# # Rework of the last two units' drain: final token mix and attention output split into halves over idle PSUM banks, with the final add moved to VectorE

A Trainium2 kernel in raw Bass, reviewed for correctness before it was run.

## The reference

~~~python
import numpy as np
import jax
import jax.numpy as jnp
def _softmax(x, axis=-1):
    return jax.nn.softmax(x, axis=axis)
def _gelu(x):
    return jax.nn.gelu(x, approximate=True)
def _silu(x):
    return jax.nn.silu(x)
def _sigmoid(x):
    return jax.nn.sigmoid(x)
def _layernorm(x, axis=-1, eps=1e-05):
    m = jnp.mean(x, axis=axis, keepdims=True)
    v = jnp.var(x, axis=axis, keepdims=True)
    return (x - m) / jnp.sqrt(v + eps)
def _scatter_add(tgt, idx, src, axis=0):
    return tgt.at[idx].add(src)
def _segment_sum(src, seg, n):
    return jax.ops.segment_sum(src, seg, n)
kernel_name = 'mk_prb_d1_jaxref_r8_5249ec'
def setup_inputs(seed: int=0):
    np.random.seed(seed)
    _w = jnp.asarray
    def _L0_attn_setup():
        import jax, jax.numpy as jnp
        import numpy as np
        N_EMBD = 128
        BLOCK_SIZE = 256
        ATTN_SPAN = 32
        LN_EPS = 1e-05
        def _band_mask(T, span, dtype):
            ones = jnp.ones((T, T), dtype=dtype)
            return jnp.tril(ones, 0) * (1.0 - jnp.tril(ones, -span))
        def _layer_norm(h, w, b):
            mu = jnp.mean(h, axis=-1, keepdims=True)
            var = jnp.var(h, axis=-1, keepdims=True)
            return (h - mu) * jax.lax.rsqrt(var + LN_EPS) * w + b
        key = jax.random.key(seed)
        k_x, k_w, k_b, k_lw = jax.random.split(key, 4)
        B, T, C = (4, BLOCK_SIZE, N_EMBD)
        x = jax.random.normal(k_x, (B, T, C), dtype=jnp.float32)
        lim = 1.0 / np.sqrt(C)
        W_qkv = jax.random.uniform(k_w, (C, 3 * C), minval=-lim, maxval=lim, dtype=jnp.float32)
        b_qkv = jax.random.uniform(k_b, (3 * C,), minval=-lim, maxval=lim, dtype=jnp.float32)
        ln_w = jnp.ones((C,), dtype=jnp.float32)
        ln_b = jnp.zeros((C,), dtype=jnp.float32)
        return {'x': x, 'W_qkv': W_qkv, 'b_qkv': b_qkv, 'ln_w': ln_w, 'ln_b': ln_b}
    _L0_attn_in = _L0_attn_setup()
    def _L0_ffn_setup():
        import jax, jax.numpy as jnp
        import numpy as np
        INT4_QMAX = 7.0
        def simulate_quantize_int4(w):
            scale = jnp.max(jnp.abs(w)) / INT4_QMAX
            q = jnp.clip(jnp.round(w / scale), -8.0, 7.0)
            return q * scale
        key = jax.random.key(seed)
        k_x, k_w, k_bias, k_a, k_b = jax.random.split(key, 5)
        d_in, features, rank = (128, 128, 16)
        x = jax.random.normal(k_x, (4, 1024, d_in), dtype=jnp.float32)
        kernel = jax.random.normal(k_w, (d_in, features), dtype=jnp.float32)
        bias = jax.random.normal(k_bias, (features,), dtype=jnp.float32)
        a = jax.random.normal(k_a, (d_in, rank), dtype=jnp.float32) * (1.0 / np.sqrt(d_in))
        b = jax.random.normal(k_b, (rank, features), dtype=jnp.float32) * 0.01
        return {'x': x, 'kernel': kernel, 'bias': bias, 'a': a, 'b': b}
    _L0_ffn_in = _L0_ffn_setup()
    _d = {'L0_attn_x': _L0_attn_in['x'], 'L0_attn_W_qkv': _L0_attn_in['W_qkv'], 'L0_attn_b_qkv': _L0_attn_in['b_qkv'], 'L0_attn_ln_w': _L0_attn_in['ln_w'], 'L0_attn_ln_b': _L0_attn_in['ln_b'], 'L0_ffn_kernel': _L0_ffn_in['kernel'], 'L0_ffn_bias': _L0_ffn_in['bias'], 'L0_ffn_a': _L0_ffn_in['a'], 'L0_ffn_b': _L0_ffn_in['b']}
    _x0 = _d['L0_attn_x']
    _d['L0_attn_x'] = jax.random.normal(jax.random.fold_in(jax.random.key(seed), 1), (4, 1024, 128), dtype=_x0.dtype)
    del _x0
    return _d
def reference(L0_attn_x, L0_attn_W_qkv, L0_attn_b_qkv, L0_attn_ln_w, L0_attn_ln_b, L0_ffn_kernel, L0_ffn_bias, L0_ffn_a, L0_ffn_b):
    def _L0_attn_ref(x, W_qkv, b_qkv, ln_w, ln_b):
        import jax, jax.numpy as jnp
        import numpy as np
        N_EMBD = 128
        BLOCK_SIZE = 256
        ATTN_SPAN = 32
        LN_EPS = 1e-05
        def _band_mask(T, span, dtype):
            ones = jnp.ones((T, T), dtype=dtype)
            return jnp.tril(ones, 0) * (1.0 - jnp.tril(ones, -span))
        def _layer_norm(h, w, b):
            mu = jnp.mean(h, axis=-1, keepdims=True)
            var = jnp.var(h, axis=-1, keepdims=True)
            return (h - mu) * jax.lax.rsqrt(var + LN_EPS) * w + b
        B, T, C = x.shape
        qkv = x @ W_qkv + b_qkv
        q, k, v = jnp.split(qkv, 3, axis=-1)
        scale = np.sqrt(C * ATTN_SPAN).astype(np.float32)
        scores = jnp.einsum('bid,bjd->bij', q, k) / scale
        scores = scores * _band_mask(T, ATTN_SPAN, x.dtype)[None, :, :]
        out = jnp.einsum('bij,bjd->bid', scores, v)
        return _layer_norm(out, ln_w, ln_b)
    def _L0_ffn_ref(x, kernel, bias, a, b):
        import jax, jax.numpy as jnp
        import numpy as np
        INT4_QMAX = 7.0
        def simulate_quantize_int4(w):
            scale = jnp.max(jnp.abs(w)) / INT4_QMAX
            q = jnp.clip(jnp.round(w / scale), -8.0, 7.0)
            return q * scale
        w = simulate_quantize_int4(kernel)
        y = jnp.einsum('bsd,df->bsf', x, w) + bias
        lora = jnp.einsum('bsr,rf->bsf', jnp.einsum('bsd,dr->bsr', x, a), b)
        return y + lora
    x = L0_attn_x
    xn = _layernorm(x, axis=-1)
    x = x + _L0_attn_ref(xn, L0_attn_W_qkv, L0_attn_b_qkv, L0_attn_ln_w, L0_attn_ln_b) + _L0_ffn_ref(xn, L0_ffn_kernel, L0_ffn_bias, L0_ffn_a, L0_ffn_b)
    return x
_drawn_inputs = setup_inputs
def setup_inputs(seed=0):
    import zlib
    import numpy as np
    out = dict(_drawn_inputs(seed))
    spreads = {'L0_attn_ln_w': (1.0, 0.6), 'L0_attn_ln_b': (0.0, 0.8)}
    factors = {'L0_attn_b_qkv': 4.042, 'L0_ffn_a': 8.0, 'L0_ffn_b': 8.0}
    for name, (base, spread) in spreads.items():
        noise = np.random.default_rng([zlib.crc32(name.encode()), seed]).standard_normal(out[name].shape)
        drawn = base * np.exp(spread * noise) if base else spread * noise
        out[name] = jnp.asarray(drawn.astype(out[name].dtype))
    for name, factor in factors.items():
        out[name] = (out[name] * factor).astype(out[name].dtype)
    return out
~~~

## The kernel before

This version passed the check below.

~~~python
import concourse.bass as bass
from concourse import mybir
from contextlib import ExitStack
F32 = mybir.dt.float32
I32 = mybir.dt.int32
ALU = mybir.AluOpType
ACT = mybir.ActivationFunctionType
AX = mybir.AxisListType
def band_block_kernel(nc, x, w_qkv, b_qkv, ln_w, ln_b, w_ffn, bias_ffn, lora_a, lora_b, out):
    C = 128
    B, T, _ = x.shape
    TILES = 4
    UTOK = TILES * C
    HALFU = TILES // 2
    HEAD = 3
    UNITS = T // UTOK
    SPAN = 32
    REACH = C + SPAN
    HALF = C // 2
    RANK = lora_a.shape[1]
    EPS = 1e-5
    SCORE_SCALE = 1.0 / float(C * SPAN) ** 0.5
    QMAX = 7.0
    ROUND = 12582912.0
    TOP12 = -4096
    WARM = (10, 0, 0)
    assert UNITS == 2 and x.shape[2] == C
    x_v = x.rearrange("b (u k p) c -> b u p k c", u=UNITS, p=C)
    out_v = out.rearrange("b (u k p) c -> b u p k c", u=UNITS, p=C)
    with ExitStack() as ctx:
        def sb(name, shape, dt=F32):
            return ctx.enter_context(nc.sbuf_tensor(name, shape, dt))
        def pb(name, shape=(128, 512)):
            return ctx.enter_context(nc.psum_tensor(name, list(shape), F32))
        def sem(name):
            return ctx.enter_context(nc.semaphore(name))
        wqkv_sb = sb("wqkv_sb", [C, 3 * C])
        bqkv_row = sb("bqkv_row", [1, 3 * C])
        bias_rows = sb("bias_rows", [2, C])
        wf_raw = sb("wf_raw", [C, C])
        a_sb = sb("a_sb", [C, RANK])
        b_sb = sb("b_sb", [RANK, C])
        lnw_b = sb("lnw_b", [C, C])
        ident = sb("ident", [C, C])
        centre = sb("centre", [C, C])
        ones = sb("ones", [C, C])
        inv_rows = sb("inv_rows", [2, C])
        mask = sb("mask", [C, REACH])
        minus_half = sb("minus_half", [C, TILES])
        eps_col = sb("eps_col", [C, TILES])
        qkvT = sb("qkvT", [C, 3 * C])
        warm_out = sb("warm_out", [C, 1])
        g_sb = sb("g_sb", [C, C])
        wv_sb = sb("wv_sb", [C, C])
        aT_sb = sb("aT_sb", [RANK, C])
        wf_sb = sb("wf_sb", [C, C])
        small = sb("small", [C, 12])
        amax, gmax, q0, e7a, e7, scale, rscale, nrscale, sc_hi, sc_lo = (small[:, n:n + 1] for n in range(10))
        dmax = sb("dmax", [C, C])
        quo = sb("quo", [C, C])
        quo_hi = sb("quo_hi", [C, C])
        quo_lo = sb("quo_lo", [C, C])
        res = sb("res", [C, 4, C])
        quo2 = sb("quo2", [C, C])
        qint = sb("qint", [C, C])
        qclip = sb("qclip", [C, C])
        wq4 = sb("wq4", [C, C])
        x_sb = sb("x_sb", [C, B * UNITS * TILES, C])
        stats = [sb(f"stats{h}", [C, TILES, 6]) for h in range(2)]
        meanvar = [sb(f"meanvar{h}", [C, TILES, 2]) for h in range(2)]
        vareps = [sb(f"vareps{h}", [C, TILES]) for h in range(2)]
        rstd = [sb(f"rstd{h}", [C, TILES]) for h in range(2)]
        mr = [sb(f"mr{h}", [C, TILES]) for h in range(2)]
        shift = [sb(f"shift{h}", [C, TILES]) for h in range(2)]
        xt = [sb(f"xt{h}", [C, TILES, C]) for h in range(2)]
        xt_carry = sb("xt_carry", [C, C])
        xtT = [sb(f"xtT{h}", [C, UTOK]) for h in range(2)]
        zT = [sb(f"zT{h}", [C, UTOK]) for h in range(2)]
        sm = [sb(f"sm{h}", [C, TILES, REACH]) for h in range(2)]
        sxT = [sb(f"sxT{h}", [C, UTOK]) for h in range(2)]
        sq_junk = sb("sq_junk", [C, TILES, C])
        ssq = [sb(f"ssq{h}", [C, TILES]) for h in range(2)]
        vareps2 = [sb(f"vareps2{h}", [C, TILES]) for h in range(2)]
        rstd2 = [sb(f"rstd2{h}", [C, TILES]) for h in range(2)]
        att = [sb(f"att{h}", [C, TILES, C]) for h in range(2)]
        xy = [sb(f"xy{h}", [C, TILES, C]) for h in range(2)]
        res_out = [sb(f"res_out{h}", [C, TILES, C]) for h in range(2)]
        w_ps = pb("w_ps")
        xT_ps = pb("xT_ps")
        z_ps = pb("z_ps")
        s_ps = [pb(f"s_ps{n}") for n in range(2)]
        sx_ps = pb("sx_ps")
        o_ps = [pb("o_ps"), w_ps]
        y_ps = pb("y_ps")
        wqkv_in, bqkv_in, biasf_in, lnb_in, wf_in, a_in, b_in, lnw_in = (
            sem(n) for n in ("wqkv_in", "bqkv_in", "biasf_in", "lnb_in", "wf_in", "a_in", "b_in", "lnw_in"))
        x_first_in = sem("x_first_in")
        x_in = [sem(f"x_in{h}") for h in range(2)]
        stored = [sem(f"stored{h}") for h in range(2)]
        ones_set = sem("ones_set")
        ident_set = sem("ident_set")
        centre_set = sem("centre_set")
        mask_set = sem("mask_set")
        pool_chain = sem("pool_chain")
        s_ps_zeroed = sem("s_ps_zeroed")
        qkvT_done = sem("qkvT_done")
        qkvT_ready = sem("qkvT_ready")
        aT_done = sem("aT_done")
        aT_ready = sem("aT_ready")
        g_done = sem("g_done")
        g_ready = sem("g_ready")
        wv_done = sem("wv_done")
        wv_ready = sem("wv_ready")
        dmax_ready = sem("dmax_ready")
        gmax_done = sem("gmax_done")
        dve_chain = sem("dve_chain")
        wq4_ready = sem("wq4_ready")
        wf_done = sem("wf_done")
        wf_ready = sem("wf_ready")
        bn_done = sem("bn_done")
        stats_ready = sem("stats_ready")
        vareps_chain = sem("vareps_chain")
        rstd_ready = sem("rstd_ready")
        shift_chain = sem("shift_chain")
        shift_ready = sem("shift_ready")
        xt_head_ready = sem("xt_head_ready")
        xt_tail_ready = sem("xt_tail_ready")
        carry_ready = sem("carry_ready")
        xT_done = sem("xT_done")
        xtT_ready = sem("xtT_ready")
        z_done = sem("z_done")
        zT_ready = sem("zT_ready")
        s_done = sem("s_done")
        sm_ready = sem("sm_ready")
        sx_done = sem("sx_done")
        sxT_ready = sem("sxT_ready")
        o_done = sem("o_done")
        ssq_ready = sem("ssq_ready")
        rstd2_chain = sem("rstd2_chain")
        rstd2_ready = sem("rstd2_ready")
        att_ready = sem("att_ready")
        y_done = sem("y_done")
        xy_ready = sem("xy_ready")
        res_ready = [sem(f"res_ready{h}") for h in range(2)]
        def unit_of_x(i, h, k, count=1):
            first = (2 * i + h) * TILES + k
            if isinstance(first, int):
                return x_sb[:, first:first + count, :]
            return x_sb[:, bass.ds(first, count), :]
        block = ctx.enter_context(nc.Block())
        @block.sync
        def _(sp):
            for h in range(UNITS):
                sp.sem_inc(stored[h], 16)
            sp.dma_start(x_sb[:, 0:HALFU, :], x_v[0, 0, :, 0:HALFU, :]).then_inc(x_first_in, 16)
            sp.dma_start(x_sb[:, HALFU:TILES, :], x_v[0, 0, :, HALFU:TILES, :]).then_inc(x_in[0], 16)
            sp.dma_start(bqkv_row[:, :], b_qkv.rearrange("(a n) -> a n", a=1)).then_inc(bqkv_in, 16)
            sp.dma_start(x_sb[:, TILES:2 * TILES, :], x_v[0, 1]).then_inc(x_in[1], 16)
            sp.dma_start(a_sb[:, :], lora_a).then_inc(a_in, 16)
            sp.wait_ge(x_in[0], 16)
            sp.dma_start(x_sb[:, 2 * TILES:3 * TILES, :], x_v[1, 0]).then_inc(x_in[0], 16)
            sp.dma_start(b_sb[:, :], lora_b).then_inc(b_in, 16)
            sp.dma_start(bias_rows[0:1, :], bias_ffn.rearrange("(a n) -> a n", a=1)).then_inc(biasf_in, 16)
            sp.dma_start(bias_rows[1:2, :], ln_b.rearrange("(a n) -> a n", a=1)).then_inc(lnb_in, 16)
            sp.wait_ge(x_in[1], 16)
            sp.dma_start(x_sb[:, 3 * TILES:4 * TILES, :], x_v[1, 1]).then_inc(x_in[1], 16)
            sp.dma_start(lnw_b[:, :], ln_w.rearrange("(a n) -> a n", a=1).to_broadcast([C, C])).then_inc(lnw_in, 16)
            with sp.Fori(2, B) as i:
                for h in range(UNITS):
                    sp.wait_ge(x_in[h], 16 * i)
                    sp.dma_start(x_sb[:, bass.ds((2 * i + h) * TILES, TILES), :], x_v[i, h]).then_inc(x_in[h], 16)
            with sp.Fori(0, B) as i:
                for h in range(UNITS):
                    sp.wait_ge(res_ready[h], i + 1)
                    sp.dma_start(out_v[i, h], res_out[h][:, :, :]).then_inc(stored[h], 16)
            for h in range(UNITS):
                sp.wait_ge(stored[h], 16 * (B + 1))
        @block.gpsimd
        def _(pool):
            nc.gpsimd.memset(ones[:, :], 1.0).then_inc(ones_set, 1)
            nc.gpsimd.memset(centre[:, :], -1.0 / C)
            nc.gpsimd.memset(inv_rows[:, :], 1.0 / C)
            nc.gpsimd.memset(ident[:, :], 0.0)
            nc.gpsimd.memset(minus_half[:, :], -0.5)
            nc.gpsimd.memset(eps_col[:, :], EPS)
            nc.gpsimd.memset(mask[:, :], 1.0).then_inc(pool_chain, 1)
            pool.wait_ge(pool_chain, 1)
            nc.gpsimd.affine_select(out=centre[:, :], in_=centre[:, :], compare_op=ALU.not_equal,
                                    fill=1.0 - 1.0 / C, base=0, pattern=[[-1, C]],
                                    channel_multiplier=1).then_inc(centre_set, 1)
            nc.gpsimd.affine_select(out=ident[:, :], in_=ident[:, :], compare_op=ALU.not_equal, fill=1.0,
                                    base=0, pattern=[[-1, C]], channel_multiplier=1).then_inc(ident_set, 1)
            nc.gpsimd.affine_select(out=mask[:, :], in_=mask[:, :], compare_op=ALU.is_ge, fill=0.0,
                                    base=0, pattern=[[1, REACH]], channel_multiplier=-1).then_inc(pool_chain, 1)
            pool.wait_ge(pool_chain, 2)
            nc.gpsimd.affine_select(out=mask[:, :], in_=mask[:, :], compare_op=ALU.is_ge, fill=0.0,
                                    base=SPAN - 1, pattern=[[-1, REACH]],
                                    channel_multiplier=1).then_inc(mask_set, 1)
            def inverse_deviation(i, h):
                u = 2 * i + h
                pool.wait_ge(stats_ready, u + 1)
                if not isinstance(u, int) or u >= 2:
                    pool.wait_ge(xt_head_ready, u - 1)
                nc.gpsimd.tensor_tensor(vareps[h][:, :], meanvar[h][:, :, 1], eps_col[:, :],
                                        ALU.add).then_inc(vareps_chain, 1)
                pool.wait_ge(vareps_chain, u + 1)
                nc.gpsimd.tensor_tensor(rstd[h][:, :], vareps[h][:, :], minus_half[:, :],
                                        ALU.pow).then_inc(rstd_ready, 1)
            def second_norm(i, h):
                u = 2 * i + h
                pool.wait_ge(ssq_ready, u + 1)
                nc.gpsimd.tensor_tensor(vareps2[h][:, :], ssq[h][:, :], eps_col[:, :],
                                        ALU.add).then_inc(rstd2_chain, 1)
                pool.wait_ge(rstd2_chain, u + 1)
                nc.gpsimd.tensor_tensor(rstd2[h][:, :], vareps2[h][:, :], minus_half[:, :],
                                        ALU.pow).then_inc(rstd2_ready, 1)
            def finish(i, h):
                u = 2 * i + h
                pool.wait_ge(att_ready, u + 1)
                pool.wait_ge(xy_ready, u + 1)
                pool.wait_ge(stored[h], 16 * (i + 1))
                nc.gpsimd.tensor_tensor(res_out[h][:, :, :], att[h][:, :, :], xy[h][:, :, :],
                                        ALU.add).then_inc(res_ready[h], 1)
            for u in range(3):
                inverse_deviation(u // 2, u % 2)
            with pool.Fori(0, B - 2) as i:
                for h in range(UNITS):
                    inverse_deviation(*((i + 1, 1), (i + 2, 0))[h])
                    second_norm(i, h)
                    finish(i, h)
            for u in range(2 * (B - 2), 2 * B):
                if u == 2 * (B - 2):
                    inverse_deviation(B - 1, 1)
                second_norm(u // 2, u % 2)
                finish(u // 2, u % 2)
        @block.scalar
        def _(act):
            act.dma_start(wqkv_sb[:, :], w_qkv).then_inc(wqkv_in, 16)
            act.dma_start(wf_raw[:, :], w_ffn).then_inc(wf_in, 16)
            act.wait_ge(ones_set, 1)
            nc.scalar.activation(warm_out[:, :], ones[:, 0:1], ACT.Square)
            def evacuate_xT(i, h):
                act.wait_ge(xT_done, 2 * i + h + 1)
                nc.scalar.activation(xtT[h][:, :], xT_ps[:, :], ACT.Copy).then_inc(xtT_ready, 1)
            def evacuate_z(i, h):
                act.wait_ge(z_done, 2 * i + h + 1)
                nc.scalar.activation(zT[h][:, :], z_ps[:, :], ACT.Copy).then_inc(zT_ready, 1)
            def evacuate_sx(i, h):
                act.wait_ge(sx_done, 2 * i + h + 1)
                nc.scalar.activation(sxT[h][:, :], sx_ps[:, :], ACT.Copy).then_inc(sxT_ready, 1)
            def square_sums(i, h):
                act.wait_ge(o_done, 2 * i + h + 1)
                for k in range(TILES):
                    last = nc.scalar.activation(sq_junk[:, k, :], o_ps[h][:, k * C:(k + 1) * C], ACT.Square,
                                                scale=float(C) ** -0.5,
                                                accum_out=ssq[h][:, k:k + 1])
                last.then_inc(ssq_ready, 1)
            def keep_carry(i):
                act.wait_ge(xt_tail_ready, 2 * i + 1)
                if not isinstance(i, int) or i > 0:
                    act.wait_ge(sx_done, 2 * i)
                nc.scalar.activation(xt_carry[:, :], xt[0][:, TILES - 1, :], ACT.Copy).then_inc(carry_ready, 1)
            def normalise(i, h, k, head=HEAD):
                if k == 0:
                    act.wait_ge(shift_ready, 2 * i + h + 1)
                ins = nc.scalar.activation(xt[h][:, k:k + 1, :], unit_of_x(i, h, k), ACT.Identity,
                                           scale=rstd[h][:, k:k + 1], bias=shift[h][:, k:k + 1])
                if k == head - 1:
                    ins.then_inc(xt_head_ready, 1)
            act.wait_ge(qkvT_done, 1)
            nc.scalar.activation(qkvT[:, :], w_ps[:, 0:3 * C], ACT.Copy).then_inc(qkvT_ready, 1)
            for k in range(HALFU):
                normalise(0, 0, k, HALFU)
            act.wait_ge(g_done, 1)
            nc.scalar.activation(g_sb[:, :], z_ps[:, 0:C], ACT.Copy, scale=SCORE_SCALE).then_inc(g_ready, 1)
            evacuate_xT(0, 0)
            act.wait_ge(aT_done, 1)
            nc.scalar.activation(aT_sb[:, :], y_ps[0:RANK, 0:C], ACT.Copy).then_inc(aT_ready, 1)
            act.wait_ge(wv_done, 1)
            nc.scalar.activation(wv_sb[:, :], o_ps[0][:, 0:C], ACT.Copy).then_inc(wv_ready, 1)
            keep_carry(0)
            evacuate_z(0, 0)
            def step(i, h, following, second):
                if following:
                    evacuate_xT(*following)
                evacuate_sx(i, h)
                if second:
                    normalise(*second, 0)
                if following:
                    evacuate_z(*following)
                if second:
                    normalise(*second, 1)
                square_sums(i, h)
                if second:
                    normalise(*second, 2)
                if h and following:
                    keep_carry(i + 1)
            for k in range(HEAD):
                normalise(0, 1, k)
            evacuate_xT(0, 1)
            evacuate_sx(0, 0)
            normalise(1, 0, 0)
            evacuate_z(0, 1)
            normalise(1, 0, 1)
            square_sums(0, 0)
            act.wait_ge(wf_done, 1)
            nc.scalar.activation(wf_sb[:, :], w_ps[:, 0:C], ACT.Copy).then_inc(wf_ready, 1)
            normalise(1, 0, 2)
            with act.Fori(0, B - 2) as i:
                step(i, 1, (i + 1, 0), (i + 1, 1))
                step(i + 1, 0, (i + 1, 1), (i + 2, 0))
            step(B - 2, 1, (B - 1, 0), (B - 1, 1))
            step(B - 1, 0, (B - 1, 1), None)
            step(B - 1, 1, None, None)
        @block.vector
        def _(dve):
            def link(count, ins):
                ins.then_inc(dve_chain, 1)
                dve.wait_ge(dve_chain, count)
            def moments(i, h):
                dve.wait_ge(x_in[h], 16 * (i + 1))
                for k in range(TILES):
                    last = nc.vector.bn_stats(stats[h][:, k, :], unit_of_x(i, h, k))
                last.then_inc(bn_done, 1)
            def aggregate(h):
                for k in range(TILES):
                    last = nc.vector.bn_aggr(meanvar[h][:, k, :], stats[h][:, k, :])
                last.then_inc(stats_ready, 1)
            def make_shift(i, h):
                u = 2 * i + h
                dve.wait_ge(rstd_ready, u + 1)
                nc.vector.scalar_tensor_tensor(mr[h][:, :], meanvar[h][:, :, 0], -1.0, rstd[h][:, :],
                                               ALU.mult, ALU.mult).then_inc(shift_chain, 1)
                dve.wait_ge(shift_chain, u + 1)
                nc.vector.tensor_scalar(shift[h][:, :], mr[h][:, :], 1.0, None, ALU.add).then_inc(shift_ready, 1)
            def normalise(i, h, head=HEAD):
                u = 2 * i + h
                if not isinstance(u, int) or u >= 2:
                    dve.wait_ge(sx_done, u - 1)
                    if h == 0:
                        dve.wait_ge(carry_ready, i)
                dve.wait_ge(shift_ready, u + 1)
                for k in range(head, TILES):
                    last = nc.vector.tensor_scalar(xt[h][:, k:k + 1, :], unit_of_x(i, h, k), rstd[h][:, k:k + 1],
                                                   shift[h][:, k:k + 1], ALU.mult, ALU.add)
                last.then_inc(xt_tail_ready, 1)
            def mask_scores(i, h, n):
                dve.wait_ge(s_done, 2 * (2 * i + h) + n + 1)
                nc.vector.tensor_tensor(
                    sm[h][:, 2 * n:2 * n + 2, :],
                    s_ps[n][:, 0:2 * REACH].rearrange("p (k r) -> p k r", k=2),
                    mask[:, :].unsqueeze(1).to_broadcast([C, 2, REACH]), ALU.mult).then_inc(sm_ready, 1)
            def add_residual(i, h):
                dve.wait_ge(y_done, 2 * i + h + 1)
                nc.vector.tensor_tensor(xy[h][:, :, :], y_ps[:, :].rearrange("p (k c) -> p k c", k=TILES),
                                        unit_of_x(i, h, 0, TILES), ALU.add).then_inc(xy_ready, 1)
            def second_norm(i, h):
                dve.wait_ge(rstd2_ready, 2 * i + h + 1)
                for k in range(TILES):
                    last = nc.vector.scalar_tensor_tensor(att[h][:, k, :], o_ps[h][:, k * C:(k + 1) * C],
                                                          rstd2[h][:, k:k + 1], lnw_b[:, :], ALU.mult, ALU.mult)
                last.then_inc(att_ready, 1)
            nc.vector.memset(s_ps[0][:, :], 0.0)
            nc.vector.memset(s_ps[1][:, :], 0.0).then_inc(s_ps_zeroed, 1)
            dve.wait_ge(x_first_in, 16)
            for k in range(TILES):
                if k == HALFU:
                    dve.wait_ge(x_in[0], 16)
                last = nc.vector.bn_stats(stats[0][:, k, :], x_sb[:, k, :])
            last.then_inc(bn_done, 1)
            dve.wait_ge(bn_done, 1)
            aggregate(0)
            dve.wait_ge(wf_in, 16)
            link(1, nc.vector.tensor_reduce(amax, wf_raw[:, :], AX.X, ALU.max, apply_absolute_value=True))
            dve.wait_ge(ident_set, 1)
            nc.vector.tensor_scalar(dmax[:, :], ident[:, :], amax, None, ALU.mult).then_inc(dmax_ready, 1)
            moments(0, 1)
            make_shift(0, 0)
            normalise(0, 0, HALFU)
            dve.wait_ge(bn_done, 2)
            aggregate(1)
            dve.wait_ge(gmax_done, 1)
            link(2, nc.vector.tensor_reduce(gmax, sx_ps[:, 0:C], AX.X, ALU.max))
            link(3, nc.vector.tensor_scalar(q0, gmax, 1.0 / QMAX, None, ALU.mult))
            link(4, nc.vector.scalar_tensor_tensor(e7a, q0, -(QMAX + 1.0), gmax, ALU.mult, ALU.add))
            link(5, nc.vector.tensor_tensor(e7, e7a, q0, ALU.add))
            link(6, nc.vector.scalar_tensor_tensor(scale, e7, 1.0 / QMAX, q0, ALU.mult, ALU.add))
            link(7, nc.vector.reciprocal(rscale, scale))
            nc.vector.tensor_scalar(nrscale, rscale, -1.0, None, ALU.mult)
            link(8, nc.vector.tensor_scalar(sc_hi.bitcast(I32), scale.bitcast(I32), TOP12, None, ALU.bitwise_and))
            nc.vector.tensor_tensor(sc_lo, scale, sc_hi, ALU.subtract)
            link(9, nc.vector.tensor_scalar(quo[:, :], wf_raw[:, :], rscale, None, ALU.mult))
            make_shift(0, 1)
            normalise(0, 1)
            moments(1, 0)
            dve.wait_ge(bn_done, 3)
            aggregate(0)
            dve.wait_ge(mask_set, 1)
            for n in range(2):
                mask_scores(0, 0, n)
            link(10, nc.vector.tensor_scalar(quo_hi[:, :].bitcast(I32), quo[:, :].bitcast(I32), TOP12, None,
                                             ALU.bitwise_and))
            nc.vector.scalar_tensor_tensor(res[:, 0, :], quo_hi[:, :], sc_hi, wf_raw[:, :], ALU.mult, ALU.subtract)
            link(11, nc.vector.tensor_tensor(quo_lo[:, :], quo[:, :], quo_hi[:, :], ALU.subtract))
            link(12, nc.vector.scalar_tensor_tensor(res[:, 1, :], quo_hi[:, :], sc_lo, res[:, 0, :], ALU.mult, ALU.add))
            link(13, nc.vector.scalar_tensor_tensor(res[:, 2, :], quo_lo[:, :], sc_hi, res[:, 1, :], ALU.mult, ALU.add))
            link(14, nc.vector.scalar_tensor_tensor(res[:, 3, :], quo_lo[:, :], sc_lo, res[:, 2, :], ALU.mult, ALU.add))
            link(15, nc.vector.scalar_tensor_tensor(quo2[:, :], res[:, 3, :], nrscale, quo[:, :], ALU.mult, ALU.add))
            make_shift(1, 0)
            link(16, nc.vector.tensor_scalar(qint[:, :], quo2[:, :], ROUND, ROUND, ALU.add, ALU.subtract))
            link(17, nc.vector.tensor_scalar(qclip[:, :], qint[:, :], QMAX, -QMAX - 1.0, ALU.min, ALU.max))
            nc.vector.tensor_scalar(wq4[:, :], qclip[:, :], scale, None, ALU.mult).then_inc(wq4_ready, 1)
            def step(i, h, following, second, third):
                if third:
                    moments(*third)
                    dve.wait_ge(bn_done, 2 * third[0] + third[1] + 1)
                if second:
                    normalise(*second)
                if third:
                    aggregate(third[1])
                if following:
                    for n in range(2):
                        mask_scores(*following, n)
                if third:
                    make_shift(*third)
                add_residual(i, h)
                second_norm(i, h)
            dve.wait_ge(lnw_in, 16)
            with dve.Fori(0, B - 2) as i:
                step(i, 0, (i, 1), (i + 1, 0), (i + 1, 1))
                step(i, 1, (i + 1, 0), (i + 1, 1), (i + 2, 0))
            step(B - 2, 0, (B - 2, 1), (B - 1, 0), (B - 1, 1))
            step(B - 2, 1, (B - 1, 0), (B - 1, 1), None)
            step(B - 1, 0, (B - 1, 1), None, None)
            step(B - 1, 1, None, None, None)
        @block.tensor
        def _(pe):
            def used(counter, u):
                if not isinstance(u, int) or u > 0:
                    pe.wait_ge(counter, u)
            def transpose_unit(i, h):
                u = 2 * i + h
                pe.wait_ge(xt_head_ready, u + 1)
                pe.wait_ge(xt_tail_ready, u + 1)
                used(xtT_ready, u)
                for k in range(TILES):
                    last = nc.tensor.transpose(xT_ps[:, k * C:(k + 1) * C], xt[h][:, k, :], ident[:, :])
                last.then_inc(xT_done, 1)
            def project_z(i, h):
                u = 2 * i + h
                pe.wait_ge(xtT_ready, u + 1)
                used(zT_ready, u)
                nc.tensor.matmul(z_ps[:, :], g_sb[:, :], xtT[h][:, :], start=True, stop=True).then_inc(z_done, 1)
            def scores(i, h):
                u = 2 * i + h
                pe.wait_ge(zT_ready, u + 1)
                for n in range(2):
                    used(sm_ready, 2 * u - 1 + n)
                    for k in (2 * n, 2 * n + 1):
                        for a in range(2):
                            key = k * C + a * HALF
                            queries = min(HALF + SPAN, UTOK - key)
                            col = (k - 2 * n) * REACH + a * HALF
                            last = nc.tensor.matmul(s_ps[n][a * HALF:(a + 1) * HALF, col:col + queries],
                                                    xtT[h][:, key:key + HALF], zT[h][:, key:key + queries],
                                                    start=True, stop=True)
                    if n == 1 and h == 1:
                        last = nc.tensor.matmul(s_ps[1][HALF:C, REACH + C:2 * REACH], xtT[0][:, UTOK - HALF:UTOK],
                                                zT[1][:, 0:SPAN], start=True, stop=True)
                    last.then_inc(s_done, 1)
            def mix_tokens(i, h):
                u = 2 * i + h
                pe.wait_ge(sm_ready, 2 * u + 2)
                used(sxT_ready, u)
                if h:
                    pe.wait_ge(carry_ready, i + 1)
                for k in range(TILES):
                    queries = min(REACH, UTOK - k * C)
                    last = nc.tensor.matmul(sx_ps[:, k * C:k * C + queries], xt[h][:, k, :], sm[h][:, k, 0:queries],
                                            start=(k == 0), stop=(k == TILES - 1 and not h), skip_group_check=True)
                if h:
                    last = nc.tensor.matmul(sx_ps[:, 0:SPAN], xt_carry[:, :], sm[h][:, TILES - 1, C:REACH],
                                            start=False, stop=True, skip_group_check=True)
                last.then_inc(sx_done, 1)
            def attention_out(i, h):
                u = 2 * i + h
                pe.wait_ge(sxT_ready, u + 1)
                used(att_ready, u - 1)
                for k in range(TILES):
                    last = nc.tensor.matmul(o_ps[h][:, k * C:(k + 1) * C], sxT[h][:, k * C:(k + 1) * C], wv_sb[:, :],
                                            start=True, stop=True)
                last.then_inc(o_done, 1)
            def ffn(i, h):
                u = 2 * i + h
                used(xy_ready, u)
                for k in range(TILES):
                    last = nc.tensor.matmul(y_ps[:, k * C:(k + 1) * C], xtT[h][:, k * C:(k + 1) * C], wf_sb[:, :],
                                            start=True, stop=True)
                last.then_inc(y_done, 1)
            def keep_busy(count, bank):
                for _ in range(count):
                    nc.tensor.matmul(bank[:, 0:C], ones[:, :], ones[:, :], start=True, stop=True)
            pe.wait_ge(ones_set, 1)
            keep_busy(WARM[0], o_ps[0])
            pe.wait_ge(centre_set, 1)
            pe.wait_ge(wqkv_in, 16)
            pe.wait_ge(bqkv_in, 16)
            for n in range(3):
                cols = slice(n * C, (n + 1) * C)
                nc.tensor.matmul(w_ps[:, cols], wqkv_sb[:, cols], centre[:, :], start=True, stop=False)
                last = nc.tensor.matmul(w_ps[:, cols], bqkv_row[:, cols], inv_rows[0:1, :], start=False, stop=True)
            last.then_inc(qkvT_done, 1)
            pe.wait_ge(dmax_ready, 1)
            nc.tensor.matmul(sx_ps[:, 0:C], ones[:, :], dmax[:, :], start=True, stop=True).then_inc(gmax_done, 1)
            pe.wait_ge(qkvT_ready, 1)
            nc.tensor.matmul(z_ps[:, 0:C], qkvT[:, 0:C], qkvT[:, C:2 * C], start=True, stop=True).then_inc(g_done, 1)
            keep_busy(WARM[1], w_ps)
            pe.wait_ge(ident_set, 1)
            transpose_unit(0, 0)
            pe.wait_ge(a_in, 16)
            nc.tensor.matmul(y_ps[0:RANK, 0:C], a_sb[:, :], centre[:, :], start=True, stop=True).then_inc(aT_done, 1)
            nc.tensor.matmul(o_ps[0][:, 0:C], qkvT[:, 2 * C:3 * C], centre[:, :], start=True, stop=True).then_inc(wv_done, 1)
            keep_busy(WARM[2], w_ps)
            pe.wait_ge(g_ready, 1)
            project_z(0, 0)
            pe.wait_ge(s_ps_zeroed, 1)
            scores(0, 0)
            transpose_unit(0, 1)
            pe.wait_ge(gmax_done, 1)
            pe.wait_ge(dve_chain, 2)
            mix_tokens(0, 0)
            project_z(0, 1)
            pe.wait_ge(wv_ready, 1)
            attention_out(0, 0)
            scores(0, 1)
            pe.wait_ge(wq4_ready, 1)
            pe.wait_ge(aT_ready, 1)
            pe.wait_ge(b_in, 16)
            pe.wait_ge(biasf_in, 16)
            pe.wait_ge(lnb_in, 16)
            nc.tensor.matmul(w_ps[:, 0:C], centre[:, :], wq4[:, :], start=True, stop=False)
            nc.tensor.matmul(w_ps[:, 0:C], aT_sb[:, :], b_sb[:, :], start=False, stop=False)
            nc.tensor.matmul(w_ps[:, 0:C], inv_rows[:, :], bias_rows[:, :], start=False, stop=True).then_inc(wf_done, 1)
            pe.wait_ge(wf_ready, 1)
            ffn(0, 0)
            def step(i, h, following):
                if following:
                    transpose_unit(*following)
                mix_tokens(i, h)
                if following:
                    project_z(*following)
                attention_out(i, h)
                if following:
                    scores(*following)
                ffn(i, h)
            step(0, 1, (1, 0))
            with pe.Fori(0, B - 2) as i:
                step(i + 1, 0, (i + 1, 1))
                step(i + 1, 1, (i + 2, 0))
            step(B - 1, 0, (B - 1, 1))
            step(B - 1, 1, None)
_INS = ['L0_attn_x', 'L0_attn_W_qkv', 'L0_attn_b_qkv', 'L0_attn_ln_w', 'L0_attn_ln_b',
        'L0_ffn_kernel', 'L0_ffn_bias', 'L0_ffn_a', 'L0_ffn_b']
_OUTS = [((4, 1024, 128), 'float32')]
def kernel(**inputs):
    import numpy as _np
    import concourse.bacc as _bacc
    from concourse import mybir as _mybir
    from concourse.bass_utils import run_bass_kernel_spmd as _run
    nc = _bacc.Bacc("TRN2", target_bir_lowering=False, num_devices=1)
    arrays, args = {}, []
    for name in _INS:
        a = _np.ascontiguousarray(inputs[name])
        arrays[f"in_{name}_dram"] = a
        args.append(nc.dram_tensor(f"in_{name}_dram", a.shape, _mybir.dt.from_np(a.dtype), kind="ExternalInput").ap())
    for i, (shape, dtype) in enumerate(_OUTS):
        dt = _mybir.dt.from_np(_np.dtype(dtype))
        args.append(nc.dram_tensor(f"out_{i}_dram", shape, dt, kind="ExternalOutput").ap())
    band_block_kernel(nc, *args)
    r = _run(nc, [arrays], core_ids=[0])
    got = tuple(r.results[0][f"out_{i}_dram"] for i in range(len(_OUTS)))
    return got[0]
~~~

## The change

The change shortens the serial tail after the last unit's scores. The last unit's token mix and attention output run as two half-units in banks that are idle by then, so TensorE, ScalarE and VectorE can overlap. VectorE multiplies the attention output by the layer-norm weight while ScalarE still sums squares. Once the inverse deviation arrives, one fused multiply-add per tile finishes the result. The last unit's output is stored in two halves, so the first store starts early.

~~~diff
--- before.py
+++ after.py
@@ -11,8 +11,9 @@
     B, T, _ = x.shape
     TILES = 4
     UTOK = TILES * C
     HALFU = TILES // 2
+    HTOK = HALFU * C
     HEAD = 3
     UNITS = T // UTOK
     SPAN = 32
     REACH = C + SPAN
@@ -91,8 +92,10 @@
         s_ps = [pb(f"s_ps{n}") for n in range(2)]
         sx_ps = pb("sx_ps")
         o_ps = [pb("o_ps"), w_ps]
         y_ps = pb("y_ps")
+        last_sx = (sx_ps, z_ps)
+        last_o = (w_ps, xT_ps)
         wqkv_in, bqkv_in, biasf_in, lnb_in, wf_in, a_in, b_in, lnw_in = (
             sem(n) for n in ("wqkv_in", "bqkv_in", "biasf_in", "lnb_in", "wf_in", "a_in", "b_in", "lnw_in"))
         x_first_in = sem("x_first_in")
         x_in = [sem(f"x_in{h}") for h in range(2)]
@@ -141,8 +144,12 @@
         att_ready = sem("att_ready")
         y_done = sem("y_done")
         xy_ready = sem("xy_ready")
         res_ready = [sem(f"res_ready{h}") for h in range(2)]
+        half_sx_done = sem("half_sx_done")
+        half_sxT_ready = sem("half_sxT_ready")
+        half_o_done = sem("half_o_done")
+        half_weighted = sem("half_weighted")
         def unit_of_x(i, h, k, count=1):
             first = (2 * i + h) * TILES + k
             if isinstance(first, int):
                 return x_sb[:, first:first + count, :]
@@ -168,14 +175,20 @@
             with sp.Fori(2, B) as i:
                 for h in range(UNITS):
                     sp.wait_ge(x_in[h], 16 * i)
                     sp.dma_start(x_sb[:, bass.ds((2 * i + h) * TILES, TILES), :], x_v[i, h]).then_inc(x_in[h], 16)
-            with sp.Fori(0, B) as i:
+            with sp.Fori(0, B - 1) as i:
                 for h in range(UNITS):
                     sp.wait_ge(res_ready[h], i + 1)
                     sp.dma_start(out_v[i, h], res_out[h][:, :, :]).then_inc(stored[h], 16)
-            for h in range(UNITS):
-                sp.wait_ge(stored[h], 16 * (B + 1))
+            sp.wait_ge(res_ready[0], B)
+            sp.dma_start(out_v[B - 1, 0], res_out[0][:, :, :]).then_inc(stored[0], 16)
+            for n in range(2):
+                half = slice(n * HALFU, (n + 1) * HALFU)
+                sp.wait_ge(res_ready[1], B + n)
+                sp.dma_start(out_v[B - 1, 1, :, half, :], res_out[1][:, half, :]).then_inc(stored[1], 16)
+            sp.wait_ge(stored[0], 16 * (B + 1))
+            sp.wait_ge(stored[1], 16 * (B + 2))
         @block.gpsimd
         def _(pool):
             nc.gpsimd.memset(ones[:, :], 1.0).then_inc(ones_set, 1)
             nc.gpsimd.memset(centre[:, :], -1.0 / C)
@@ -231,9 +244,10 @@
             for u in range(2 * (B - 2), 2 * B):
                 if u == 2 * (B - 2):
                     inverse_deviation(B - 1, 1)
                 second_norm(u // 2, u % 2)
-                finish(u // 2, u % 2)
+                if u < 2 * (B - 1):
+                    finish(u // 2, u % 2)
         @block.scalar
         def _(act):
             act.dma_start(wqkv_sb[:, :], w_qkv).then_inc(wqkv_in, 16)
             act.dma_start(wf_raw[:, :], w_ffn).then_inc(wf_in, 16)
@@ -310,9 +324,19 @@
                 step(i, 1, (i + 1, 0), (i + 1, 1))
                 step(i + 1, 0, (i + 1, 1), (i + 2, 0))
             step(B - 2, 1, (B - 1, 0), (B - 1, 1))
             step(B - 1, 0, (B - 1, 1), None)
-            step(B - 1, 1, None, None)
+            for n in range(2):
+                act.wait_ge(half_sx_done, n + 1)
+                nc.scalar.activation(sxT[1][:, n * HTOK:(n + 1) * HTOK], last_sx[n][:, 0:HTOK],
+                                     ACT.Copy).then_inc(half_sxT_ready, 1)
+            for n in range(2):
+                act.wait_ge(half_o_done, n + 1)
+                for k in range(HALFU):
+                    col = n * HALFU + k
+                    last = nc.scalar.activation(sq_junk[:, col, :], last_o[n][:, k * C:(k + 1) * C], ACT.Square,
+                                                scale=float(C) ** -0.5, accum_out=ssq[1][:, col:col + 1])
+            last.then_inc(ssq_ready, 1)
         @block.vector
         def _(dve):
             def link(count, ins):
                 ins.then_inc(dve_chain, 1)
@@ -359,8 +383,22 @@
                 for k in range(TILES):
                     last = nc.vector.scalar_tensor_tensor(att[h][:, k, :], o_ps[h][:, k * C:(k + 1) * C],
                                                           rstd2[h][:, k:k + 1], lnw_b[:, :], ALU.mult, ALU.mult)
                 last.then_inc(att_ready, 1)
+            def weight(i, h, n, tiles, bank):
+                nc.vector.tensor_tensor(att[h][:, n:n + tiles, :],
+                                        bank[:, 0:tiles * C].rearrange("p (k c) -> p k c", k=tiles),
+                                        lnw_b[:, :].unsqueeze(1).to_broadcast([C, tiles, C]),
+                                        ALU.mult).then_inc(half_weighted, 1)
+            def finish(i, h):
+                dve.wait_ge(rstd2_ready, 2 * i + h + 1)
+                dve.wait_ge(stored[h], 16 * (i + 1))
+                dve.wait_ge(xy_ready, 2 * i + h + 1)
+                for k in range(TILES):
+                    last = nc.vector.scalar_tensor_tensor(res_out[h][:, k, :], att[h][:, k, :], rstd2[h][:, k:k + 1],
+                                                          xy[h][:, k, :], ALU.mult, ALU.add)
+                    if k == TILES - 1 or (h == 1 and k == HALFU - 1):
+                        last.then_inc(res_ready[h], 1)
             nc.vector.memset(s_ps[0][:, :], 0.0)
             nc.vector.memset(s_ps[1][:, :], 0.0).then_inc(s_ps_zeroed, 1)
             dve.wait_ge(x_first_in, 16)
             for k in range(TILES):
@@ -430,10 +468,21 @@
                 step(i, 0, (i, 1), (i + 1, 0), (i + 1, 1))
                 step(i, 1, (i + 1, 0), (i + 1, 1), (i + 2, 0))
             step(B - 2, 0, (B - 2, 1), (B - 1, 0), (B - 1, 1))
             step(B - 2, 1, (B - 1, 0), (B - 1, 1), None)
-            step(B - 1, 0, (B - 1, 1), None, None)
-            step(B - 1, 1, None, None, None)
+            for n in range(2):
+                mask_scores(B - 1, 1, n)
+            dve.wait_ge(o_done, 2 * B - 1)
+            weight(B - 1, 0, 0, TILES, o_ps[0])
+            add_residual(B - 1, 0)
+            dve.wait_ge(half_weighted, 1)
+            finish(B - 1, 0)
+            for n in range(2):
+                dve.wait_ge(half_o_done, n + 1)
+                weight(B - 1, 1, n * HALFU, HALFU, last_o[n])
+            add_residual(B - 1, 1)
+            dve.wait_ge(half_weighted, 3)
+            finish(B - 1, 1)
         @block.tensor
         def _(pe):
             def used(counter, u):
                 if not isinstance(u, int) or u > 0:
@@ -557,9 +606,31 @@
             with pe.Fori(0, B - 2) as i:
                 step(i + 1, 0, (i + 1, 1))
                 step(i + 1, 1, (i + 2, 0))
             step(B - 1, 0, (B - 1, 1))
-            step(B - 1, 1, None)
+            pe.wait_ge(sm_ready, 4 * B)
+            pe.wait_ge(carry_ready, B)
+            pe.wait_ge(sxT_ready, 2 * B - 1)
+            pe.wait_ge(zT_ready, 2 * B)
+            for n in range(2):
+                first = n * HALFU
+                spill = xt_carry[:, :] if n == 0 else xt[1][:, first - 1, :]
+                spill_tile = (first - 1) % TILES
+                nc.tensor.matmul(last_sx[n][:, 0:REACH], xt[1][:, first, :], sm[1][:, first, :],
+                                 start=True, stop=False, skip_group_check=True)
+                nc.tensor.matmul(last_sx[n][:, 0:SPAN], spill, sm[1][:, spill_tile, C:REACH],
+                                 start=False, stop=False, skip_group_check=True)
+                nc.tensor.matmul(last_sx[n][:, C:HTOK], xt[1][:, first + 1, :], sm[1][:, first + 1, 0:C],
+                                 start=False, stop=True, skip_group_check=True).then_inc(half_sx_done, 1)
+            pe.wait_ge(att_ready, 2 * B - 2)
+            for n in range(2):
+                pe.wait_ge(half_sxT_ready, n + 1)
+                for k in range(HALFU):
+                    col = n * HTOK + k * C
+                    last = nc.tensor.matmul(last_o[n][:, k * C:(k + 1) * C], sxT[1][:, col:col + C], wv_sb[:, :],
+                                            start=True, stop=True)
+                last.then_inc(half_o_done, 1)
+            ffn(B - 1, 1)
 _INS = ['L0_attn_x', 'L0_attn_W_qkv', 'L0_attn_b_qkv', 'L0_attn_ln_w', 'L0_attn_ln_b',
         'L0_ffn_kernel', 'L0_ffn_bias', 'L0_ffn_a', 'L0_ffn_b']
 _OUTS = [((4, 1024, 128), 'float32')]
 def kernel(**inputs):
~~~

## The check

The check is the build for the chip, then a run in the instruction-level simulator with its race detector on. The run must end, and the outputs must be finite and agree with the reference within bounds. The ways it can end:

A. it passes
B. a data race: two accesses to the same memory (SBUF, PSUM or DRAM) that nothing orders, a PSUM bank conflict among them
C. a semaphore race: a wait that different increments can meet, or an increment or clear that is not ordered with a wait and can change what the wait sees
D. deadlock or hang: instructions wait on each other for ever, whether the build finds the cycle, the simulator stops, or the run times out
E. NaN or inf turns up in an output or on the way
F. wrong values: finite, but they differ from the reference by more than the check allows
G. a read of memory that was never written or still holds another tile's data, or an access out of bounds
H. the build refuses the kernel: no space, an operand or instruction that the hardware rules do not allow, or a check of the builder such as low-precision accumulation
I. the chip stops the program with an error

## The review, before the run

B = 4, so units are u = 0..7. The new code covers the tails of u = 6 and u = 7.

**Semaphore counts.**
- `res_ready[h]`: Pool's `finish` now runs for u < 6, giving 3 increments per h. VectorE adds one for h=0 (4) and two for h=1 (4, 5). SP waits for 3, then `B`, and for h=1 `B + n` = 4, 5.
- The two incrementing engines are ordered. VectorE first waits `stored[h]` >= 64, which needs the third store, which SP issued after Pool's third increment.
- `stored[0]` ends at 16+48+16 = 80 and `stored[1]` at 16+48+32 = 96, matching the final waits. The two half stores share a semaphore, but the only later wait needs every increment.
- `o_done` and `sx_done` stop at 7, and `att_ready` stops at 6. No remaining wait asks for more.
- `ssq_ready` and `rstd2_ready` still reach 8, `sm_ready` 16 and `carry_ready` 4.

**Deadlock.** `ffn(3,0)` is issued before TensorE waits for `sm_ready` 16, so VectorE's `add_residual(3,0)` can proceed. `ffn(3,1)` needs `xy_ready` 7, which precedes unit 7's `weight`, `add_residual` and `finish` on VectorE. Pool's `second_norm` for u=6 and 7 needs only `ssq_ready`. No cycle found.

**Bank reuse.**
- `sx_ps` is free after `sxT_ready` 7 and `z_ps` after `zT_ready` 8; both are waited for.
- `w_ps` (unit 5's output) is free after `pe.wait_ge(att_ready, 2 * B - 2)`, which also covers ScalarE's earlier squares.
- `xT_ps` is free because `project_z(3,1)` already waited for `xtT_ready` 8.
- TensorE writes `z_ps` while ScalarE reads `sx_ps`, and `xT_ps` while `w_ps` is read. These are distinct banks.

**Half-unit mixing.**
- In each half, the `start=True` matmul writes columns 0:160 and clears the bank's written bits. The spill adds to 0:32.
- The third matmul covers 128:256, adding on 128:160 and overwriting 160:256. The old `mix_tokens` relied on the same rule.
- Spill sources are right: n=0 uses `xt_carry` with `sm[1]` tile 3, columns C:REACH. n=1 uses tile 1 of `xt[1]` and `sm[1]`. Tile 3's own spill columns stay reserved for the carry.

**SBUF reuse.**
- `att[0]` and `xy[0]` are rewritten for u=6 without first waiting for `rstd2_ready` 7. VectorE already waited for `rstd2_ready` 6 in `second_norm(2,1)`, and Pool produced that after `finish` of u=4. The old `xy` path used the same ordering.
- For u=7, `finish(3,0)` waits for `rstd2_ready` 7, which follows Pool's `finish` of u=5.
- `ssq[1]`, `rstd2[1]` and `vareps2[1]` are protected through `att_ready` 6.
- `sxT[1]` is rewritten only after TensorE has passed `attention_out(2,1)`.
- `res_out` is rewritten only after `stored[h]` >= 64. Its two halves are disjoint, so storing one while computing the other is safe.
- Same-engine reads in the new `finish` are fenced by `half_weighted` (1, then 3) and `xy_ready` (7, 8).

**Shapes and numerics.** The `lnw_b` broadcast has the same form as the existing `mask` broadcast. `weight` has one PSUM input and one SBUF input, and `lnw_in` is waited for earlier. (o·w)·rstd + xy differs from the old order only in rounding. All `ssq` columns 0..3 are written before the single `ssq_ready` increment. Every new read has a writer.

**Least trusted place.** `weight` reads `o_ps[0]`, `w_ps` and `xT_ps` under the same semaphore that releases ScalarE's `ACT.Square` reads: `o_done` 7, and `half_o_done` n+1. Nothing orders the two engines.

Previously VectorE reached `o_ps[h]` only after `rstd2_ready`, hence after ScalarE. For u=7 the overlap is intended and likely real. The Trainium skill's PSUM page says two engines on one bank and quadrant collide on silicon, reads against reads included.

As a data race, though, it is read against read, with no write to those banks afterwards. A happens-before detector reports conflicts that include a write. Whether this check also enforces bank exclusivity between readers is the open risk.

Chances: A 0.62, B 0.27, C 0.03, D 0.02, E 0.01, F 0.02, G 0.01, H 0.01, I 0.01.

Forecast: A

## The result

The version failed with a data race.

~~~text
PsumBankConflict: PSUM bank conflict (core 0): DVE READ(o_ps) and the earlier Activation READ(o_ps) both use PSUM bank 6, partitions 0-31, and nothing orders them: the earlier instruction is Activation instruction #86 and engine DVE is only synchronized with Activation instructions through #82. Two engines may not access one 2048-byte PSUM bank within the same 32-partition quadrant at the same time, reads included and whether or not their bytes overlap (here partitions 0-127 on Activation and 0-127 on DVE): the bank is one single-ported RAM per partition and the hardware does not arbitrate. On trn2 the NEFF runs to completion and NRT reports TRAINIUM_NC_ERROR_TYPE_PSUM_COLLISION (NRT_EXEC_COMPLETED_WITH_ERR, code 1004), a colliding read can return corrupted data and a colliding Activation or DVE write is mostly dropped; measured for every pairing of a PE write, an Activation read or write and a DVE read or write in one block, clean across quadrants and across banks. Order the two with a semaphore wait, or put them on different banks. (neuron-cc's scheduler fences such pairs, in a pass concourse does not run; Tile serializes the accesses to each PSUM bank.)
Prior Instruction I-431 : ACT Activation out=[dt.float32@sq_junk_set+384:[[512, 128], [1, 128]], dt.float32@ssq0_set+3:[[4, 128], [1, 1]]] in=[dt.float32@o_ps_set+384:[[512, 128], [1, 128]], 0, 0.08838834764831845, 0] func=ActivationFunctionType.Square  update:S[ssq_ready]++1
Current Instruction I-784 : DVE TensorTensor wait:S[o_done]>=7 out=[dt.float32@att0_set:[[512, 128], [1, 512]]] in=[dt.float32@o_ps_set:[[512, 128], [1, 512]], dt.float32@lnw_b_set:[[128, 128], [0, 4], [1, 128]]] op=AluOpType.mult  update:S[half_weighted]++1
~~~

## The repair

A later version passed the same check. Against the failing version:

~~~diff
--- before.py
+++ after.py
@@ -148,7 +148,8 @@
         half_sx_done = sem("half_sx_done")
         half_sxT_ready = sem("half_sxT_ready")
         half_o_done = sem("half_o_done")
-        half_weighted = sem("half_weighted")
+        half_ssq_ready = sem("half_ssq_ready")
+        weighted = sem("weighted")
         def unit_of_x(i, h, k, count=1):
             first = (2 * i + h) * TILES + k
             if isinstance(first, int):
@@ -221,7 +222,10 @@
                                         ALU.pow).then_inc(rstd_ready, 1)
             def second_norm(i, h):
                 u = 2 * i + h
-                pool.wait_ge(ssq_ready, u + 1)
+                if isinstance(u, int) and u == 2 * B - 1:
+                    pool.wait_ge(half_ssq_ready, 2)
+                else:
+                    pool.wait_ge(ssq_ready, u + 1)
                 nc.gpsimd.tensor_tensor(vareps2[h][:, :], ssq[h][:, :], eps_col[:, :],
                                         ALU.add).then_inc(rstd2_chain, 1)
                 pool.wait_ge(rstd2_chain, u + 1)
@@ -335,7 +339,7 @@
                     col = n * HALFU + k
                     last = nc.scalar.activation(sq_junk[:, col, :], last_o[n][:, k * C:(k + 1) * C], ACT.Square,
                                                 scale=float(C) ** -0.5, accum_out=ssq[1][:, col:col + 1])
-            last.then_inc(ssq_ready, 1)
+                last.then_inc(half_ssq_ready, 1)
         @block.vector
         def _(dve):
             def link(count, ins):
@@ -388,7 +392,7 @@
                 nc.vector.tensor_tensor(att[h][:, n:n + tiles, :],
                                         bank[:, 0:tiles * C].rearrange("p (k c) -> p k c", k=tiles),
                                         lnw_b[:, :].unsqueeze(1).to_broadcast([C, tiles, C]),
-                                        ALU.mult).then_inc(half_weighted, 1)
+                                        ALU.mult).then_inc(weighted, 1)
             def finish(i, h):
                 dve.wait_ge(rstd2_ready, 2 * i + h + 1)
                 dve.wait_ge(stored[h], 16 * (i + 1))
@@ -471,16 +475,17 @@
             step(B - 2, 1, (B - 1, 0), (B - 1, 1), None)
             for n in range(2):
                 mask_scores(B - 1, 1, n)
-            dve.wait_ge(o_done, 2 * B - 1)
+            dve.wait_ge(ssq_ready, 2 * B - 1)
             weight(B - 1, 0, 0, TILES, o_ps[0])
             add_residual(B - 1, 0)
-            dve.wait_ge(half_weighted, 1)
+            dve.wait_ge(weighted, 1)
             finish(B - 1, 0)
-            for n in range(2):
-                dve.wait_ge(half_o_done, n + 1)
-                weight(B - 1, 1, n * HALFU, HALFU, last_o[n])
+            dve.wait_ge(half_ssq_ready, 1)
+            weight(B - 1, 1, 0, HALFU, last_o[0])
             add_residual(B - 1, 1)
-            dve.wait_ge(half_weighted, 3)
+            dve.wait_ge(half_ssq_ready, 2)
+            weight(B - 1, 1, HALFU, HALFU, last_o[1])
+            dve.wait_ge(weighted, 3)
             finish(B - 1, 1)
         @block.tensor
         def _(pe):
~~~

## Which parts matter

Each of these was run through the same check:

- the repair without its part at lines 224 to 224 (from `pool.wait_ge(ssq_ready, u + 1)`) of the failing version: deadlocked ("DeadlockException: Deadlock detected! / simulate(): machine quiescent with 7 timeline(s) still parked — deadlock: /   core 0 I-1123: parked on DeviceAcquire { device: Engine { engine: Pool, component: WAIT_STAGE }, role: OTHER, parts: DeviceParts { mask: 65535, mode: 0 } }")
- the repair without its part at lines 338 to 338 (from `last.then_inc(ssq_ready, 1)`) of the failing version: deadlocked ("DeadlockException: Deadlock detected! / simulate(): machine quiescent with 10 timeline(s) still parked — deadlock: /   core 0 I-1123: parked on DeviceAcquire { device: Engine { engine: Pool, component: WAIT_STAGE }, role: OTHER, parts: DeviceParts { mask: 65535, mode: 0 } }")

## Why

**The fault.** Two engines read one PSUM bank at a time that nothing orders. For unit u = 6 (`B - 1 = 3`, h = 0) the attention output lies in `o_ps[0]`, which is bank 6 in the message. ScalarE reads it in `square_sums`, released by `act.wait_ge(o_done, 2 * i + h + 1)`, which is 7. The new VectorE code reads the same bank in `weight(B - 1, 0, 0, TILES, o_ps[0])`, released by `dve.wait_ge(o_done, 2 * B - 1)`, which is also 7. One TensorE increment releases both readers, and neither waits for the other.

The old code was ordered by its data flow. `second_norm` on VectorE waited for `rstd2_ready`, which Pool raises only after `ssq_ready`, which ScalarE raises on its last square. The change moved the weight multiply ahead of that wait, because the multiply does not need the deviation. The same wait had also kept the two engines apart on the bank.

**The message.** The prior instruction is the square that writes `ssq0_set+3` from `o_ps_set+384`, so it is tile k = 3 with h = 0. The current one is the `TensorTensor` with `wait:S[o_done]>=7` and `half_weighted++1`, the first call of `weight`. The square must belong to unit 6. VectorE had already waited for `rstd2_ready` 6 in `second_norm(2, 1)`, which orders all squares through unit 5.

The numbers fit this. VectorE's newest knowledge of ScalarE comes through `mask_scores(B - 1, 1, n)`: scores of unit 7 follow `zT_ready` 8, raised by `evacuate_z(3, 1)`. ScalarE's next four instructions are the squares. If the last square is #86, the z copy is #82, the number in the message.

**The same pattern again.** For unit 7, each `weight` waits on `half_o_done` n + 1, and so do the squares of that half. This affects `w_ps` and `xT_ps`. The simulator reported only the first conflict, so these two are established by reading alone.

**What the repair does.**
- `dve.wait_ge(ssq_ready, 2 * B - 1)` puts VectorE behind the last square of unit 6. This removes the reported conflict.
- `dve.wait_ge(half_ssq_ready, 1)` and `dve.wait_ge(half_ssq_ready, 2)` do the same for the two halves of unit 7.
- `last.then_inc(half_ssq_ready, 1)`, now inside the loop, supplies one increment per half. Pool's new branch waits for 2 of them.

This is a cure: the reads no longer overlap, because each wait is met by an increment on the reading instruction itself. It gives up the planned overlap of the multiply with the squares of the same bank. The multiply can still run while Pool computes the deviation.

**What the runs of parts show.** Without Pool's new branch, Pool waits in `second_norm(3, 1)` for `ssq_ready` 8. ScalarE's last `ssq_ready` increment comes earlier, in `step(B - 1, 0, ...)`, and makes it 7, so Pool waits for ever. Without the ScalarE part, `half_ssq_ready` is never raised. VectorE waits for 1 before the first half's `weight`, and Pool waits for 2, both on an increment that no instruction makes.

Both parts are therefore needed once the other lines are in. They are counter plumbing, and neither run tests the VectorE waits. The smaller repair with only the first VectorE wait was not run.

Renaming `half_weighted` to `weighted` has nothing to do with the fault. Moving `add_residual(B - 1, 1)` between the two halves orders no bank.

**Not settled.** No run shows how far the two reads overlapped in time.

## On a chip

Yes, whenever the two reads overlap in time. The Trainium skill's PSUM page reports measurements in which a ScalarE read and a VectorE read on one bank and quadrant raise `PSUM_COLLISION`, end the run with status 1004 and mostly return wrong data. Nothing shown times these two reads on a chip, so how often this kernel would collide is open.

## The review in hindsight

The review named the cause. Under its least trusted place it listed `o_ps[0]`, `w_ps` and `xT_ps`, the shared `o_done` 7 and `half_o_done` n+1, and said "Nothing orders the two engines." It also saw that VectorE had formerly come after ScalarE through `rstd2_ready`. It then chose A, with 0.27 on B.

The step that went wrong is "As a data race, though, it is read against read, with no write to those banks afterwards. A happens-before detector reports conflicts that include a write." That is the rule for ordinary memory, carried over to PSUM without support. The hardware rule the review had just cited says the bank is exclusive between engines, reads included. Under that rule the absence of a later write is no defence.

The code gave no second line of defence either. Before the change, the tail's VectorE read of `o_ps[h]` sat behind `rstd2_ready`. After it, the wait placed directly in front of the read was on TensorE's semaphore, the one that also starts ScalarE, and no earlier VectorE wait covers those squares. Having found an unordered pair and a rule that forbids it, the review had no line of code left to close the suspicion.

Its other checks (counts, bank reuse, column ranges of the half mixes) agree with the result: the repaired version keeps those parts and passes, except that `ssq_ready` now stops at 7 and `half_ssq_ready` counts the last unit's halves.

## What to carry to other kernels

When a change moves a PSUM read earlier, list every other engine that reads or writes that bank and find the semaphore that separates each pair. Read against read counts, as the Trainium skill's PSUM page states. A data dependency that is removed may have been the only thing keeping two readers apart. When an increment moves to a new semaphore, move every wait that counted on it as well, and the reverse: the partial repair that left Pool's wait on the old semaphore deadlocked, and so did the one that moved the waits but not the increment.
